# A change to a kernel

A Trainium2 kernel in raw Bass. Each change is traced through the code before it is run; then its result is given, and at the end why.

## The inputs

From the reference program:

~~~python
kernel_name = 'mk_flamingo_gated_d2_seqx_r4_8e3410'
~~~

The reference program's inputs, by name, type and shape:

~~~text
x: float32 [16, 100, 256]
ctx_1024: float32 [16, 361, 256]
g_xattn: float32 [2]
g_ffn: float32 [2]
L0_xattn_wq: float32 [256, 256]
L0_xattn_bq: float32 [256]
L0_xattn_wk: float32 [256, 256]
L0_xattn_bk: float32 [256]
L0_xattn_wv: float32 [256, 256]
L0_xattn_bv: float32 [256]
L0_xattn_wo: float32 [256, 256]
L0_xattn_bo: float32 [256]
L0_xattn_w1: float32 [256, 1024]
L0_xattn_b1: float32 [1024]
L0_xattn_w2: float32 [1024, 256]
L0_xattn_b2: float32 [256]
L0_xattn_g1: float32 [256]
L0_xattn_be1: float32 [256]
L0_xattn_g2: float32 [256]
L0_xattn_be2: float32 [256]
L0_ffn_gate_w: float32 [256, 8]
L0_ffn_gate_b: float32 [8]
L0_ffn_w1: float32 [8, 256, 512]
L0_ffn_b1: float32 [8, 512]
L0_ffn_w2: float32 [8, 256, 512]
L0_ffn_b2: float32 [8, 512]
L0_ffn_wg: float32 [8, 512, 512]
L0_ffn_bg: float32 [8, 512]
L0_ffn_w3: float32 [8, 512, 256]
L0_ffn_b3: float32 [8, 256]
L1_xattn_Wq_w: float32 [256, 256]
L1_xattn_Wq_b: float32 [256]
L1_xattn_Wk_w: float32 [256, 256]
L1_xattn_Wk_b: float32 [256]
L1_xattn_Wv_w: float32 [256, 256]
L1_xattn_Wv_b: float32 [256]
L1_xattn_Wo_w: float32 [256, 256]
L1_xattn_Wo_b: float32 [256]
L1_ffn_norm_scale: float32 [256]
L1_ffn_wg: float32 [256, 16]
L1_ffn_bg: float32 [16]
L1_ffn_w1: float32 [16, 256, 512]
L1_ffn_b1: float32 [16, 512]
L1_ffn_w2: float32 [16, 256, 256]
L1_ffn_b2: float32 [16, 256]
~~~

## The kernel

This version passes the check below. Parts that the changes do not touch are left out, as marked.

~~~python
from contextlib import ExitStack
import concourse.bass as bass
from concourse import mybir
ALU = mybir.AluOpType
ACT = mybir.ActivationFunctionType
F32 = mybir.dt.float32
BF16 = mybir.dt.bfloat16
I32 = mybir.dt.int32
U32 = mybir.dt.uint32
AX = mybir.AxisListType
P = 128
NT, TQ, D = 16, 100, 256
NK = 361
KCH = [(0, 121), (121, 121), (242, 119)]
KMAX = 121
H, HD = 16, 16
KD = D // P
DFF = 1024
FD = DFF // P
QUAD = 4
NQ = NT // QUAD
N4 = QUAD * TQ
NTOK = NT * TQ
PADK = 3 * KMAX
EPS = 1e-5
# ... lines 26 to 31 left out
CNT = NTOK // P + 1
C_ID, C_TRI, C_ONE, C_MASK, C_PE, C_HALF = 0, 128, 256, 384, 392, 393
C_THR, C_IOTA, C_REV0, C_REV1 = 394, 394 + CNT, 394 + CNT + 72, 394 + CNT + 80
C_N = C_REV1 + 16
A_U, A_UT = 36864, 30720
A_KT, A_CT = A_U - 4 * NK, A_U - 8 * NK
A_QT, A_QB, A_VP, A_W4, A_BC = 27520, 24320, 21248, 19200, 17408
A_PT = 17408 - 1200
A_W1 = A_PT - 4096
A_E = 17408 - 4800
A_XN = E1 * W1
A_NS = A_XN + NT * D
# ... lines 44 to 46 left out
    def __init__(self, eng, sem):
        self.eng, self.sem, self.base, self.n = eng, sem, 0, 0
    def begin(self, base):
        self.base, self.n = base, 0
    def __call__(self, ins):
        self.n += 1
        ins.then_inc(self.sem, 1)
        self.eng.wait_ge(self.sem, self.base + self.n)
def build(nc, a, out):
    with ExitStack() as ctx:
        def sb(name, shape, dt=F32):
            return ctx.enter_context(nc.sbuf_tensor(name, shape, dt))
        sems = {}
        def sem(name):
            if name not in sems:
                sems[name] = ctx.enter_context(nc.semaphore(name))
            return sems[name]
        PS = ctx.enter_context(nc.psum_tensor("PS", [P, 8, 512], F32))
        AR = sb("arena", [P, E0 * W0])
        X = sb("X", [P, NT, D])
        CST = sb("consts", [P, C_N])
        COLS = sb("bias_cols", [P, 16])
        TG = sb("tanh_gates", [P, 4])
        BR0 = sb("bias_rows0", [P, 3 * F0 + D], BF16)
        BR1 = sb("bias_rows1", [P, 2 * F1 + D], BF16)
        WORK = sb("work", [P, 4096])
        ST6 = sb("bn_stats", [P, NT, 6])
        MV = sb("mean_var", [P, NT, 2])
        RS = sb("rstd", [P, NT])
        NMX = sb("neg_max", [P, H])
        SUM = sb("exp_sum", [P, 4, 2])
        RCP = sb("exp_rcp", [P, 4, 2])
        TMP = sb("tmp_row", [P, 2, D])
        AT = sb("attn_t", [P, 2, KD * TQ])
        MXH = sb("head_max", [P, TQ])
        SMH = sb("head_sum", [P, 3, TQ])
        GW = sb("gate_w", [P, KD, 16 + 8])
        GB = sb("gate_b", [P, 16 + 8])
        GATE = sb("gates", [P, 4, NT])
        SLOT = sb("slots", [P, 4, NT], U32)
        EBI = sb("block_expert", [P, NB1], I32)
        OHB = sb("block_onehot", [P, NB1], BF16)
        OHX = sb("onehot_rows", [P, 4, P], BF16)
        XS = [nc.dram_tensor("pairs_x0", (NB0 * P, D), F32, kind="Internal").ap(),
              nc.dram_tensor("pairs_x1", (NB1 * P, D), F32, kind="Internal").ap()]
        YS = [nc.dram_tensor("pairs_y0", (NB0 * P, D), F32, kind="Internal").ap(),
              nc.dram_tensor("pairs_y1", (NB1 * P, D), F32, kind="Internal").ap()]
        IDN = CST[:, C_ID:C_ID + P]
        def ar(off, *shape):
            n = 1
            for s in shape:
                n *= s
            v = AR[:, off:off + n]
            if len(shape) == 2:
                v = v.rearrange("p (a b) -> p a b", b=shape[1])
            elif len(shape) == 3:
                v = v.rearrange("p (a b c) -> p a b c", b=shape[1], c=shape[2])
            elif len(shape) == 4:
                v = v.rearrange("p (a b c d) -> p a b c d", b=shape[1], c=shape[2], d=shape[3])
            return v
        U = ar(A_U, NT, D)
        UT = ar(A_UT, KD, NTOK)
        QT = ar(A_QT, KD, NTOK)
        CT = [ar(A_CT + 722 * i, KD, NK) for i in range(2)]
        KT = [ar(A_KT + 722 * i, KD, NK) for i in range(2)]
        VP = [ar(A_VP + 1536 * i, 3, 2, D) for i in range(2)]
        QB = [ar(A_QB + 1600 * i, KD, 8, TQ) for i in range(2)]
        PT = [ar(A_PT + 600 * i, 2, 3 * TQ) for i in range(2)]
        HT = ar(A_QT - 0, FD, N4)
        WQ, WK, WV, WO = [ar(A_W4 + 512 * i, KD, D) for i in range(4)]
        W1S, W2S = ar(A_W1, KD, DFF), ar(A_W1 + 2048, FD, D)
        BC = [ar(A_BC + D * i, D) for i in range(7)]
        EH = [ar(A_E + 1600 * i, QUAD, QUAD * TQ) for i in range(3)]
        XN = ar(A_XN, NT, D)
        NSC = ar(A_NS, D)
        ATV = [AT[:, i, :].rearrange("p (k t) -> p k t", k=KD) for i in range(2)]
        def wk(off, n):
            return WORK[:, off:off + n]
        ZERO = wk(3072, D)
        PB = [wk(2 * PADK * i, 2 * PADK).rearrange("p (j k) -> p j k", j=2) for i in range(4)]
# ... lines 127 to 129 left out
            def load(dst, src, name):
                sp.dma_start(dst, src).then_inc(sem(name), 16)
            def wload(dst, src, name, k):
                load(dst, src.rearrange("(k p) n -> p k n", k=k), name)
            def expert0(e, name):
                o = e * W0
                wload(ar(o, KD, F0), a["L0_ffn_w1"][e], name, KD)
                wload(ar(o + 1024, KD, F0), a["L0_ffn_w2"][e], name, KD)
                wload(ar(o + 2048, 4, F0), a["L0_ffn_wg"][e], name, 4)
                wload(ar(o + 4096, 4, D), a["L0_ffn_w3"][e], name, 4)
            def expert1(e, name):
                o = e * W1
                wload(ar(o, KD, 2 * F1), a["L1_ffn_w1"][e], name, KD)
                wload(ar(o + 1024, 2, D), a["L1_ffn_w2"][e], name, 2)
            def ctx_tile(b, par, s):
                load(CT[par], a["ctx_t"][b].rearrange("(k p) s -> p k s", k=KD), s)
# ... lines 146 to 167 left out
            def attn_ctx(l):
                with sp.Fori(0, (NT - 2) // 2) as r:
                    for h in range(2):
                        sp.wait_ge(sem(f"v_done{l}"), 6 * r + 3 * (h + 1))
                        ctx_tile(2 * r + h + 2, h, f"in_ct{h}" + ("" if l == 0 else "b"))
# ... lines 173 to 191 left out
                def rows(t, i):
                    return t[bass.ds(i * P, P), :]
                for i in range(2):
                    load(xin[:, i * D:(i + 1) * D], rows(XS[l], i), f"in_blk{l}_{i}")
                def fetch(i, par):
                    sp.wait_ge(sem(f"xt_done{l}"), i + 1)
                    load(xin[:, par * D:(par + 1) * D], rows(XS[l], i + 2), f"in_blk{l}_{par}")
                def store(i, par):
                    sp.wait_ge(sem(f"y_ready{l}"), i + 1)
                    load(rows(YS[l], i), yb[:, par * D:(par + 1) * D], f"y_out{l}_{par}")
# ... lines 202 to 233 left out
        def _(pool):
# ... lines 235 to 239 left out
            def rstd(n, t0=0, nt=NT):
                pool.wait_ge(sem("ln_var"), n)
                r = RS[0:TQ, t0:t0 + nt]
                nc.gpsimd.tensor_tensor(r, r, CST[0:TQ, C_HALF:C_HALF + 1].to_broadcast([TQ, nt]),
                                        ALU.pow).then_inc(sem("ln_rstd"), 1)
            def blockdiag(l, b, par, wait):
                if wait:
                    pool.wait_ge(sem(f"s_done{l}"), (8 if l == 0 else 3) * (b - 1))
                for c in range(KD):
                    q = QT[:, c, bass.ds(b * TQ, TQ)].rearrange("p (a t) -> p a t", a=1)
                    m = CST[:, C_MASK:C_MASK + 8].unsqueeze(2)
                    nc.gpsimd.tensor_tensor(QB[par][:, c], q.to_broadcast([P, 8, TQ]),
                                            m.to_broadcast([P, 8, TQ]), ALU.mult).then_inc(sem(f"qb_done{l}"), 1)
            def scatter(l, top, src):
                pool.wait_ge(sem(f"slots_ready{l}"), 1)
                pool.wait_ge(sem(f"xs_zeroed{l}"), 16)
                for t in range(NT):
                    for k in range(top):
                        nc.gpsimd.indirect_dma_start(
                            out=XS[l], out_offset=bass.IndirectOffsetOnAxis(ap=SLOT[0:TQ, k, t:t + 1], axis=0),
                            in_=src[0:TQ, t, :], in_offset=None).then_inc(sem(f"scattered{l}"), 16)
# ... lines 261 to 293 left out
            def head_weights(b, par, wait, more):
                for ch, (k0, kn) in enumerate(KCH):
                    pool.wait_ge(sem("rcp_done1"), 3 * b + ch + 1)
                    e = EH[ch][0:kn].rearrange("p a (h t) -> p (a h) t", h=QUAD)
                    r = SMH[0:kn, ch, :].rearrange("p (a t) -> p a t", a=1)
                    nc.gpsimd.tensor_tensor(e, e, r.to_broadcast([kn, H, TQ]), ALU.mult).then_inc(sem("p_done1"), 1)
                    if ch == 1 and more:
                        blockdiag(1, b + 2, par, wait)
            blockdiag(1, 0, 0, False)
# ... lines 303 to 307 left out
            head_weights(NT - 1, 1, False, False)
            rstd(12)
            rstd(13)
            scatter(1, TOP1, XN)
            gather(1, TOP1, NB1)
        @block.scalar
        def _(act):
            act.wait_ge(sem("in_gates"), 16)
            nc.scalar.activation(TG[:], TG[:], ACT.Tanh).then_inc(sem("tg_ready"), 1)
            act.wait_ge(sem("in_cols"), 16)
            def t_evac(n, g, c, bank):
                act.wait_ge(sem("tr_done"), 2 * NQ * n + KD * g + c + 1)
                nc.scalar.activation(UT[:, c, g * N4:(g + 1) * N4], PS[:, bank, 0:N4],
                                     ACT.Identity).then_inc(sem("tr_evac"), 1)
            def transposes(n):
                for g in range(NQ):
                    for c in range(KD):
                        t_evac(n, g, c, (KD * g + c) % 4)
            def k_evac(l, b, par, m):
                act.wait_ge(sem(f"k_done{l}"), 2 * b + m + 1)
                nc.scalar.activation(KT[par][:, m, :], PS[:, 7 if l == 0 else 6 + m, 0:NK], ACT.Identity,
                                     bias=COLS[:, (2 if l == 0 else 14) + m:(3 if l == 0 else 15) + m]
                                     ).then_inc(sem(f"k_evac{l}"), 1)
            def o_evac(l, b, par):
                per = 8 if l == 0 else 3
                act.wait_ge(sem(f"pv_done{l}"), per * (b + 1))
                src = PS[:, 6, 0:KD * TQ] if l == 0 else PS[:, 4:6, 0:TQ]
                dst = AT[:, par, :] if l == 0 else ATV[par]
                nc.scalar.activation(dst, src, ACT.Identity).then_inc(sem(f"o_evac{l}"), 1)
            transposes(0)
            def pt_evac(b, g, wait):
                n = 8 * b + g
                act.wait_ge(sem("t_done"), n + 1)
                if wait:
                    act.wait_ge(sem("pv_done0"), n - 1)
                nc.scalar.activation(PT[g % 2][0:KMAX], PS[0:KMAX, 4:6, 0:3 * TQ],
                                     ACT.Identity).then_inc(sem("pt_evac"), 1)
            def attn0(b, par, first, last):
                for g in range(8):
                    if g == 3 and not first:
                        o_evac(0, b - 1, 1 - par)
                    if g >= 2:
                        pt_evac(b, g - 2, not first or g >= 4)
                    elif not first:
                        pt_evac(b - 1, 6 + g, True)
                    if g in (4, 5) and not last:
                        k_evac(0, b + 1, 1 - par, g - 4)
                    n = 8 * b + g
                    act.wait_ge(sem("mx_done"), n + 1)
                    if not (first and g < 4):
                        act.wait_ge(sem("t_done"), n - 3)
                    for j in range(2):
                        ins = nc.scalar.activation(PB[g % 4][0:TQ, j, 0:NK], PS[0:TQ, 2 * (g % 2) + j, 0:NK], ACT.Exp,
                                                   bias=NMX[0:TQ, 2 * g + j:2 * g + j + 1],
                                                   accum_out=SUM[0:TQ, g % 4, j:j + 1])
                    ins.then_inc(sem("exp_done"), 1)
            act.wait_ge(sem("pb_zeroed"), 1)
            k_evac(0, 0, 0, 0)
            k_evac(0, 0, 0, 1)
            attn0(0, 0, True, False)
            with act.Fori(0, (NT - 2) // 2) as r:
                for h in range(2):
                    attn0(2 * r + h + 1, 1 - h, False, False)
            attn0(NT - 1, 1, False, True)
            pt_evac(NT - 1, 6, True)
            pt_evac(NT - 1, 7, True)
            o_evac(0, NT - 1, 1)
            for q in range(NQ):
                for c in range(KD):
                    t_evac(1, q, c, 6 + c)
                for f in range(FD):
                    act.wait_ge(sem("h_done"), FD * q + f + 1)
                    if q and f == 0:
                        act.wait_ge(sem("f_done"), QUAD * q)
                    nc.scalar.activation(HT[:, f, :], PS[:, f % 4, 0:N4], ACT.Relu,
                                         bias=COLS[:, 4 + f:5 + f]).then_inc(sem("h_evac"), 1)
            transposes(2)
            def gate_exp(l, top):
                act.wait_ge(sem(f"top_ready{l}"), 1)
                nc.scalar.activation(GATE[0:TQ, 0:top], GATE[0:TQ, 0:top], ACT.Exp).then_inc(sem(f"gate_exp{l}"), 1)
            gate_exp(0, TOP0)
            za, zt, s = wk(1024, 512), wk(2048, 512), wk(2560, 512)
            def xt_evac(l, i, par):
                act.wait_ge(sem(f"xt_done{l}"), i + 1)
                nc.scalar.activation(wk(512 + par * D, D), PS[:, 4, 0:D], ACT.Identity).then_inc(sem(f"xt_evac{l}"), 1)
            def y_evac(l, i, par, wait):
                act.wait_ge(sem(f"y_done{l}"), i + 1)
                if wait is not None:
                    act.wait_ge(sem(f"y_out{l}_{par}"), wait)
                nc.scalar.activation(wk(3584 + par * D, D), PS[:, 3, 0:D], ACT.Identity).then_inc(sem(f"y_ready{l}"), 1)
            def blocks0(i, par, first, last, yw):
                act.wait_ge(sem("a_done"), i + 1)
                nc.scalar.activation(za, PS[:, 0, :], ACT.Identity).then_inc(sem("a_copied"), 1)
                if not first:
                    act.wait_ge(sem("st_done"), i)
                    nc.scalar.activation(wk(3072, 512), PS[:, 6, :], ACT.Identity).then_inc(sem("st_evac"), 1)
                if not last:
                    xt_evac(0, i + 1, 1 - par)
                act.wait_ge(sem("zt_done"), i + 1)
                nc.scalar.activation(zt, PS[:, 5, :], ACT.Identity).then_inc(sem("zt_evac"), 1)
                if not first:
                    y_evac(0, i - 1, 1 - par, yw)
                act.wait_ge(sem("g_done"), i + 1)
                nc.scalar.activation(s, PS[:, 2, :], ACT.Silu).then_inc(sem("s_ready"), 1)
            xt_evac(0, 0, 0)
            blocks0(0, 0, True, False, None)
            blocks0(1, 1, False, False, None)
            blocks0(2, 0, False, False, None)
            R0 = (NB0 - 4) // 2
            with act.Fori(0, R0) as r:
                for h in range(2):
                    blocks0(2 * r + 3 + h, 1 - h, False, False, 16 * (r + 1))
            for i in range(2 * R0 + 3, NB0):
                blocks0(i, i % 2, False, i == NB0 - 1, 16 * ((i - 1) // 2))
            act.wait_ge(sem("st_done"), NB0)
            nc.scalar.activation(wk(3072, 512), PS[:, 6, :], ACT.Identity).then_inc(sem("st_evac"), 1)
            y_evac(0, NB0 - 1, (NB0 - 1) % 2, 16 * ((NB0 - 1) // 2))
            transposes(3)
            def attn1(b, par, first, last):
                for ch, (k0, kn) in enumerate(KCH):
                    if ch == 0 and not last:
                        k_evac(1, b + 1, 1 - par, 0)
                        k_evac(1, b + 1, 1 - par, 1)
                    if ch == 2 and not first:
                        o_evac(1, b - 1, 1 - par)
                    act.wait_ge(sem("sub_done1"), 12 * b + 4 * ch + 4)
                    nc.scalar.activation(EH[ch][0:kn], EH[ch][0:kn], ACT.Exp).then_inc(sem("exp_done1"), 1)
            k_evac(1, 0, 0, 0)
            k_evac(1, 0, 0, 1)
            attn1(0, 0, True, False)
            with act.Fori(0, (NT - 2) // 2) as r:
                for h in range(2):
                    attn1(2 * r + h + 1, 1 - h, False, False)
            attn1(NT - 1, 1, False, True)
            o_evac(1, NT - 1, 1)
            transposes(4)
            gate_exp(1, TOP1)
            def blocks1(i, par, xt, st, yw):
                if xt:
                    xt_evac(1, i + 1, 1 - par)
                act.wait_ge(sem("a_min"), i + 1)
                nc.scalar.activation(wk(1280, D), wk(1024, D), ACT.Sigmoid, scale=1.702).then_inc(sem("sig_ready"), 1)
                if yw is not None:
                    y_evac(1, i - 2, par, yw)
                if st:
                    act.wait_ge(sem("st_done1"), i)
                    nc.scalar.activation(wk(3072, D), PS[:, 6, 0:D], ACT.Identity).then_inc(sem("st_evac1"), 1)
            xt_evac(1, 0, 0)
            blocks1(0, 0, True, False, None)
            blocks1(1, 1, True, True, None)
            for i in (2, 3):
                blocks1(i, i % 2, True, True, 0)
            R1 = (NB1 - 5) // 2
            with act.Fori(0, R1) as r:
                for h in range(2):
                    blocks1(2 * r + 4 + h, h, True, True, 16 * (r + 1))
            for i in range(2 * R1 + 4, NB1):
                blocks1(i, i % 2, i + 1 < NB1, True, 16 * ((i - 2) // 2))
            y_evac(1, NB1 - 2, NB1 % 2, 16 * ((NB1 - 2) // 2))
            act.wait_ge(sem("st_done1"), NB1)
            nc.scalar.activation(wk(3072, D), PS[:, 6, 0:D], ACT.Identity).then_inc(sem("st_evac1"), 1)
            y_evac(1, NB1 - 1, (NB1 - 1) % 2, 16 * ((NB1 - 1) // 2))
        @block.vector
        def _(dve):
            link = Chain(dve, sem("v_chain"))
            dve.wait_ge(sem("in_const"), 16)
            dve.wait_ge(sem("in_x"), 16)
            def stats(t, src):
                nc.vector.bn_stats(ST6[0:TQ, t, :], src[0:TQ, t, :]).then_inc(sem("bn_done"), 1)
            def variance(t0, nt):
                st = ST6[0:TQ, t0:t0 + nt]
                me, mo, m2e, m2o = (st[:, :, c] for c in (1, 4, 2, 5))
                mean, dif, rs = MV[0:TQ, t0:t0 + nt, 0], MV[0:TQ, t0:t0 + nt, 1], RS[0:TQ, t0:t0 + nt]
                link(nc.vector.tensor_tensor(mean, me, mo, ALU.add))
                link(nc.vector.tensor_scalar(mean, mean, 0.5, None, ALU.mult))
                link(nc.vector.tensor_tensor(dif, me, mo, ALU.subtract))
                link(nc.vector.scalar_tensor_tensor(out=dif, in0=dif, scalar=0.25, in1=dif, op0=ALU.mult, op1=ALU.mult))
                link(nc.vector.tensor_tensor(rs, m2e, m2o, ALU.add))
                link(nc.vector.scalar_tensor_tensor(out=dif, in0=rs, scalar=1.0 / D, in1=dif, op0=ALU.mult, op1=ALU.add))
                nc.vector.tensor_scalar(rs, dif, EPS, None, ALU.add).then_inc(sem("ln_var"), 1)
            def apply(q, src, gamma=None, beta=None):
                for t in range(q * QUAD, (q + 1) * QUAD):
                    ins = nc.vector.tensor_scalar(U[0:TQ, t, :], src[0:TQ, t, :], MV[0:TQ, t, 0:1],
                                                  RS[0:TQ, t:t + 1], ALU.subtract, ALU.mult)
                if gamma is not None:
                    link(ins)
                    v = U[0:TQ, q * QUAD:(q + 1) * QUAD, :]
                    link(nc.vector.tensor_tensor(v, v, gamma[0:TQ].unsqueeze(1).to_broadcast([TQ, QUAD, D]), ALU.mult))
                    ins = nc.vector.tensor_tensor(v, v, beta[0:TQ].unsqueeze(1).to_broadcast([TQ, QUAD, D]), ALU.add)
                ins.then_inc(sem("ln_out"), 1)
            def norm(bn, rstd, src, gamma=None, beta=None):
                dve.wait_ge(sem("bn_done"), bn)
                variance(0, NT)
                dve.wait_ge(sem("ln_rstd"), rstd)
                for q in range(NQ):
                    apply(q, src, gamma, beta)
            def q_evac(l):
                for i in range(2 * NQ):
                    g, m = i // 2, i % 2
                    dve.wait_ge(sem(f"q_done{l}"), i + 1)
                    c = (0 if l == 0 else 12) + m
                    nc.vector.tensor_scalar(QT[:, m, g * N4:(g + 1) * N4], PS[:, 4 + i % 4, 0:N4],
                                            COLS[:, c:c + 1], None, ALU.add).then_inc(sem(f"q_evac{l}"), 1)
            def v_evac(l, b, par, c):
                kn = KCH[c][1]
                dve.wait_ge(sem(f"v_done{l}"), 3 * b + c + 1)
                bank = 7 if l == 0 else 6 + c % 2
                ps = PS[0:kn, bank, 0:D].rearrange("p (a j d) -> p a j d", j=2, d=HD)
                bv = BC[0][0:kn].rearrange("p (a j d) -> p a j d", j=2, d=HD)
                for j in range(2):
                    v = VP[par][0:kn, c, j, :].rearrange("p (a j d) -> p a j d", j=2, d=HD)
                    ins = nc.vector.tensor_tensor(v[:, :, j, :], ps[:, :, j, :], bv[:, :, j, :], ALU.add)
                ins.then_inc(sem(f"v_evac{l}"), 1)
            with dve.Fori(0, NT) as t:
                stats(t, X)
            norm(NT, 1, X)
            dve.wait_ge(sem("in_cols"), 16)
            q_evac(0)
            ch0 = Chain(dve, sem("attn_chain0"))
            def p_norm(b, g, ch):
                dve.wait_ge(sem("exp_done"), 8 * b + g + 1)
                ch(nc.vector.reciprocal(RCP[0:TQ, g % 4, :], SUM[0:TQ, g % 4, :]))
                for j in range(2):
                    v = PB[g % 4][0:TQ, j, 0:NK]
                    ins = nc.vector.tensor_scalar(v, v, RCP[0:TQ, g % 4, j:j + 1], None, ALU.mult)
                ins.then_inc(sem("p_done"), 1)
            def wo_add0(b, par):
                dve.wait_ge(sem("wo_done0"), b + 1)
                nc.vector.tensor_tensor(TMP[0:TQ, par, :], PS[0:TQ, 7, 0:D], BC[1][0:TQ], ALU.add).then_inc(
                    sem("wo_evac0"), 1)
                dve.wait_ge(sem("wo_evac0"), b + 1)
                u = U[0:TQ, b, :]
                nc.vector.tensor_tensor(u, u, TMP[0:TQ, par, :], ALU.add).then_inc(sem("wo_added0"), 1)
                dve.wait_ge(sem("wo_added0"), b + 1)
                stats(b, U)
            def attn0(b, par, first, last, ch):
                for g in range(8):
                    n = 8 * b + g
                    dve.wait_ge(sem("s_done0"), n + 1)
                    nc.vector.tensor_reduce(NMX[0:TQ, 2 * g:2 * g + 2], PS[0:TQ, 2 * (g % 2):2 * (g % 2) + 2, 0:NK],
                                            axis=AX.X, op=ALU.max, negate=True).then_inc(sem("mx_done"), 1)
                    if g > 0 or not first:
                        p_norm(*((b, g - 1) if g else (b - 1, 7)), ch)
                    if g == 0 and not first:
                        v_evac(0, b, par, 2)
                    if g == 3 and not first:
                        wo_add0(b - 1, 1 - par)
                    if g in (6, 7) and not last:
                        v_evac(0, b + 1, 1 - par, g - 6)
            dve.wait_ge(sem("in_bc"), 16 * 7)
            dve.wait_ge(sem("vp_zeroed"), 2)
            for c in range(3):
                v_evac(0, 0, 0, c)
            attn0(0, 0, True, False, ch0)
            with dve.Fori(0, (NT - 2) // 2) as r:
# ... lines 563 to 605 left out
            def route(l, top, E, nb, stride, logit_ps):
                NE = NT * E
# ... lines 608 to 610 left out
                L, SC, M, A, B, C, POS = (wk(o * 256, NE) for o in range(7))
                OH = [wk((7 + k) * 256, NE) for k in range(top)]
# ... lines 613 to 632 left out
                        else:
                            link(ins)
                link(nc.vector.tensor_copy(RS[0:TQ], GATE[0:TQ, 0, :]))
                nc.vector.tensor_tensor(GATE[0:TQ, 0:top], GATE[0:TQ, 0:top], RS[0:TQ].unsqueeze(1).to_broadcast([TQ, top, NT]),
                                        ALU.subtract).then_inc(sem(f"top_ready{l}"), 1)
                dve.wait_ge(sem(f"gate_exp{l}"), 1)
                link(nc.vector.tensor_reduce(RS[0:TQ], GATE[0:TQ, 0:top].rearrange("p k t -> p t k"), axis=AX.X, op=ALU.add))
                link(nc.vector.reciprocal(RS[0:TQ], RS[0:TQ]))
                link(nc.vector.tensor_scalar(RS[0:TQ], RS[0:TQ], TG[0:TQ, 2 + l:3 + l], None, ALU.mult))
                link(nc.vector.tensor_tensor(GATE[0:TQ, 0:top], GATE[0:TQ, 0:top], RS[0:TQ].unsqueeze(1).to_broadcast([TQ, top, NT]), ALU.mult))
                dve.wait_ge(sem(f"rank_done{l}"), 1)
                link(nc.vector.tensor_copy(C, PS[:, 1, 0:NE]))
                src, dst = C, A
                s = 1
                while s < NT:
                    link(nc.vector.tensor_tensor(dst[:, s * E:NE], src[:, s * E:NE], src[:, 0:NE - s * E], ALU.add))
                    link(nc.vector.tensor_copy(dst[:, 0:s * E], src[:, 0:s * E]))
                    src, dst = dst, (B if dst is A else A)
                    s *= 2
                cnt = src[:, NE - E:NE]
                link(nc.vector.tensor_tensor(POS, src, C, ALU.subtract))
                link(nc.vector.tensor_tensor(POS[0:TQ], POS[0:TQ], PS[0:TQ, 0, 0:NE], ALU.add))
                big = wk(11 * 256, 1040)
                cmp = big[:, 0:E * CNT].rearrange("p (e c) -> p e c", c=CNT)
                link(nc.vector.tensor_tensor(cmp, cnt.unsqueeze(2).to_broadcast([P, E, CNT]),
                                             CST[:, C_THR:C_THR + CNT].unsqueeze(1).to_broadcast([P, E, CNT]), ALU.is_gt))
                NBK, S1, S2 = (SC[:, o * E:(o + 1) * E] for o in range(3))
                link(nc.vector.tensor_reduce(NBK, cmp, axis=AX.X, op=ALU.add))
                src, dst, s = NBK, S1, 1
                while s < E:
                    link(nc.vector.tensor_tensor(dst[:, s:E], src[:, s:E], src[:, 0:E - s], ALU.add))
                    link(nc.vector.tensor_copy(dst[:, 0:s], src[:, 0:s]))
                    src, dst = dst, (S2 if dst is S1 else S1)
                    s *= 2
                link(nc.vector.tensor_tensor(dst, src, NBK, ALU.subtract))
                link(nc.vector.tensor_scalar(dst, dst, float(P), None, ALU.mult))
                link(nc.vector.tensor_tensor(v3(POS), v3(POS), dst[0:TQ].unsqueeze(1).to_broadcast([TQ, NT, E]), ALU.add))
                for k in range(top):
                    link(nc.vector.tensor_tensor(OH[k][0:TQ], OH[k][0:TQ], POS[0:TQ], ALU.mult))
                    link(nc.vector.tensor_reduce(RS[0:TQ], v3(OH[k]), axis=AX.X, op=ALU.add))
                    link(nc.vector.tensor_copy(SLOT[0:TQ, k, :], RS[0:TQ]))
                be = big[:, 0:nb * E].rearrange("p (i e) -> p i e", e=E)
                link(nc.vector.tensor_tensor(be, src.unsqueeze(1).to_broadcast([P, nb, E]),
                                             CST[:, C_IOTA:C_IOTA + nb].unsqueeze(2).to_broadcast([P, nb, E]), ALU.is_le))
                ebf = M[:, 0:nb]
                link(nc.vector.tensor_reduce(ebf, be, axis=AX.X, op=ALU.add))
                link(nc.vector.tensor_scalar(ebf, ebf, float(E - 1), None, ALU.min))
                link(nc.vector.tensor_scalar(OHB[:, 0:nb], ebf, CST[:, C_PE:C_PE + 1], None, ALU.is_equal))
                link(nc.vector.tensor_scalar(EBI[:, 0:nb], ebf, float(stride), None, ALU.mult))
                nc.vector.tensor_copy(L[0:TQ, 0:1], RS[0:TQ, 0:1]).then_inc(sem(f"slots_ready{l}"), 1)
            route(0, TOP0, E0, NB0, W0, PS[:, 6, 0:NT * E0])
            def onehot(l, i, slot, done):
                if done is not None:
                    dve.wait_ge(sem(f"y_done{l}"), done)
                nc.vector.tensor_copy(OHX[0:96, slot, :], OHB[0:96, bass.ds(i, 1)].to_broadcast([96, P])).then_inc(
                    sem(f"oh_ready{l}"), 1)
            def blocks0(i, par, more):
                dve.wait_ge(sem("ab_done0"), i + 1)
                dve.wait_ge(sem("a_copied"), i + 1)
                nc.vector.tensor_tensor(wk(1536, 512), wk(1024, 512), PS[:, 1, :], ALU.mult).then_inc(sem("z_ready"), 1)
                if more:
                    onehot(0, i + 1, 1 - par, i)
            onehot(0, 0, 0, None)
            onehot(0, 1, 1, None)
            blocks0(0, 0, False)
            R = (NB0 - 2) // 2
            with dve.Fori(0, R) as r:
                for h in range(2):
                    blocks0(2 * r + h + 1, 1 - h, True)
            for i in range(2 * R + 1, NB0):
                blocks0(i, i % 2, i + 1 < NB0)
            def combine(l, top):
                for t in range(NT):
                    for k in range(top):
                        n = t * top + k
                        dve.wait_ge(sem(f"y_back{l}_{n % 8}"), 16 * (n // 8 + 1))
                        nc.vector.scalar_tensor_tensor(out=X[0:TQ, t, :], in0=wk(1024 + (n % 8) * D, D)[0:TQ],
                                                       scalar=GATE[0:TQ, k, t:t + 1], in1=X[0:TQ, t, :],
                                                       op0=ALU.mult, op1=ALU.add).then_inc(sem(f"y_used{l}"), 1)
                        dve.wait_ge(sem(f"y_used{l}"), n + 1)
                    if l == 0:
                        stats(t, X)
            combine(0, TOP0)
            nc.vector.memset(TMP[:, 0, 0:1], 0.0).then_inc(sem("e0_all_done"), 1)
            norm(5 * NT, 11, X)
            q_evac(1)
            ch1 = Chain(dve, sem("attn_chain1"))
            def head_sum(b, c):
                kn = KCH[c][1]
                dve.wait_ge(sem("exp_done1"), 3 * b + c + 1)
                e = EH[c][0:kn].rearrange("p a (h t) -> p t (a h)", h=QUAD)
                nc.vector.tensor_reduce(SMH[0:kn, c, :], e, axis=AX.X, op=ALU.add).then_inc(sem("hsum_done1"), 1)
                dve.wait_ge(sem("hsum_done1"), 3 * b + c + 1)
                nc.vector.reciprocal(SMH[0:kn, c, :], SMH[0:kn, c, :]).then_inc(sem("rcp_done1"), 1)
            def wo_add1(b, par):
                dve.wait_ge(sem("wo_done1"), b + 1)
                nc.vector.tensor_tensor(TMP[0:TQ, par, :], PS[0:TQ, 7, 0:D], BC[1][0:TQ], ALU.add).then_inc(
                    sem("wo_evac1"), 1)
                dve.wait_ge(sem("wo_evac1"), b + 1)
                x = X[0:TQ, b, :]
                nc.vector.scalar_tensor_tensor(out=x, in0=TMP[0:TQ, par, :], scalar=TG[0:TQ, 1:2], in1=x,
                                               op0=ALU.mult, op1=ALU.add).then_inc(sem("wo_added1"), 1)
                dve.wait_ge(sem("wo_added1"), b + 1)
                stats(b, X)
            def attn1(b, par, first, last):
                for c, (k0, kn) in enumerate(KCH):
                    n = 3 * b + c
                    dve.wait_ge(sem("s_done1"), n + 1)
                    s4 = PS[0:kn, 0:4, 0:N4].rearrange("p a (h t) -> p a h t", h=QUAD)
                    nc.vector.tensor_reduce(MXH[0:kn], s4.rearrange("p a h t -> p t a h"), axis=AX.XY,
                                            op=ALU.max).then_inc(sem("hmax_done1"), 1)
                    dve.wait_ge(sem("hmax_done1"), n + 1)
                    if not first:
                        dve.wait_ge(sem("pv_done1"), 3 * (b - 1) + c + 1)
                    for bk in range(4):
                        ins = nc.vector.tensor_tensor(EH[c][0:kn, bk, :].rearrange("p (h t) -> p h t", h=QUAD), s4[:, bk],
                                                      MXH[0:kn].unsqueeze(1).to_broadcast([kn, QUAD, TQ]), ALU.subtract)
                        ins.then_inc(sem("sub_done1"), 1)
                    if c or not first:
                        head_sum(*((b, c - 1) if c else (b - 1, 2)))
                    if c == 0 and not first:
                        v_evac(1, b, par, 2)
                    if c == 1 and not last:
                        v_evac(1, b + 1, 1 - par, 0)
                        v_evac(1, b + 1, 1 - par, 1)
                    if c == 2 and not first:
                        wo_add1(b - 1, 1 - par)
            dve.wait_ge(sem("in_w4b"), 16 * 6)
            dve.wait_ge(sem("vp_zeroed"), 4)
            for c in range(3):
                v_evac(1, 0, 0, c)
            attn1(0, 0, True, False)
            with dve.Fori(0, (NT - 2) // 2) as r:
                for h in range(2):
                    attn1(2 * r + h + 1, 1 - h, False, False)
            attn1(NT - 1, 1, False, True)
            head_sum(NT - 1, 2)
            wo_add1(NT - 1, 1)
            dve.wait_ge(sem("bn_done"), 6 * NT)
            variance(0, NT)
            dve.wait_ge(sem("ln_rstd"), 12)
            RS2, var = SMH[0:TQ, 0, 0:NT], MV[0:TQ, :, 1]
            link(nc.vector.tensor_copy(RS2, RS[0:TQ]))
            link(nc.vector.tensor_tensor(var, var, RS2, ALU.mult))
            link(nc.vector.tensor_tensor(var, var, RS2, ALU.mult))
            for q in range(NQ):
                for t in range(q * QUAD, (q + 1) * QUAD):
                    ins = nc.vector.tensor_scalar(U[0:TQ, t, :], X[0:TQ, t, :], MV[0:TQ, t, 0:1], RS[0:TQ, t:t + 1],
                                                  ALU.subtract, ALU.mult)
                ins.then_inc(sem("ln_out"), 1)
            dve.wait_ge(sem("ln_out"), 6 * NQ)
            nc.vector.tensor_scalar(RS[0:TQ], var, EPS, None, ALU.add).then_inc(sem("ln_var"), 1)
            link(nc.vector.scalar_tensor_tensor(out=X[0:TQ], in0=U[0:TQ], scalar=TG[0:TQ, 3:4], in1=X[0:TQ],
                                                op0=ALU.mult, op1=ALU.add))
            dve.wait_ge(sem("ln_rstd"), 13)
            dve.wait_ge(sem("in_nsc"), 16)
            with dve.Fori(0, NT) as t:
                nc.vector.scalar_tensor_tensor(out=XN[0:TQ, t, :], in0=U[0:TQ, t, :], scalar=RS[0:TQ, bass.ds(t, 1)],
                                               in1=NSC[0:TQ], op0=ALU.mult, op1=ALU.mult).then_inc(sem("xn_out"), 1)
            dve.wait_ge(sem("xn_out"), NT)
            route(1, TOP1, E1, NB1, W1, PS[:, 6, 0:NT * E1])
            for i in range(4):
                onehot(1, i, i, None)
            ch = Chain(dve, sem("blk_chain1"))
            def blocks1(i, par, slot, done, ch):
                dve.wait_ge(sem("ab_done1"), i + 1)
                nc.vector.tensor_scalar(wk(1024, D), PS[:, par, 0:D], 7.0, None, ALU.min).then_inc(sem("a_min"), 1)
                dve.wait_ge(sem("a_min"), i + 1)
                nc.vector.tensor_scalar(wk(1536, D), PS[:, par, D:2 * D], 7.0, -7.0, ALU.min, ALU.max).then_inc(
                    sem("b_clip"), 1)
                dve.wait_ge(sem("b_clip"), i + 1)
                ch(nc.vector.scalar_tensor_tensor(out=wk(1792, D), in0=wk(1536, D), scalar=1.0, in1=wk(1024, D),
                                                  op0=ALU.add, op1=ALU.mult))
                dve.wait_ge(sem("sig_ready"), i + 1)
                nc.vector.tensor_tensor(wk(2560 + par * D, D), wk(1792, D), wk(1280, D), ALU.mult).then_inc(sem("s_ready1"), 1)
                if slot is not None:
                    onehot(1, i + 2, slot, done)
            blocks1(0, 0, None, None, ch)
            blocks1(1, 1, None, None, ch)
            R = (NB1 - 4) // 4
            with dve.Fori(0, R) as r:
                ch.begin(4 * r + 2)
                for h in range(4):
                    i = 4 * r + h + 2
                    blocks1(i, h % 2, h, i - 1, ch)
            ch.begin(4 * R + 2)
            for i in range(4 * R + 2, NB1):
                blocks1(i, i % 2, (i + 2) % 4 if i + 2 < NB1 else None, i - 1, ch)
            combine(1, TOP1)
            nc.vector.memset(TMP[:, 0, 0:1], 0.0).then_inc(sem("x_final"), 1)
        @block.tensor
        def _(pe):
            mm = nc.tensor.matmul
            pe.wait_ge(sem("in_const"), 16)
            def transposes(n, src, ready, per_quad, quads=range(NQ), b0=0, banks=4):
                for g in quads:
                    pe.wait_ge(sem(ready), per_quad(g))
                    for c in range(KD):
                        i = KD * g + c
                        if i >= banks:
                            pe.wait_ge(sem("tr_evac"), 2 * NQ * n + i - banks + 1)
                        for j in range(QUAD):
                            ins = nc.tensor.transpose(PS[:, b0 + i % banks, j * TQ:(j + 1) * TQ],
                                                      src[0:TQ, g * QUAD + j, c * P:(c + 1) * P], IDN[0:TQ, 0:TQ])
                        ins.then_inc(sem("tr_done"), 1)
            def q_proj(l, n):
                for i in range(2 * NQ):
                    g, m = i // 2, i % 2
                    if m == 0:
                        pe.wait_ge(sem("tr_evac"), 2 * NQ * n + 2 * (g + 1))
                    if i >= 4:
                        pe.wait_ge(sem(f"q_evac{l}"), i - 3)
                    for k in range(KD):
                        ins = mm(PS[:, 4 + i % 4, 0:N4], WQ[:, k, m * P:(m + 1) * P], UT[:, k, g * N4:(g + 1) * N4],
                                 start=(k == 0), stop=(k == KD - 1))
                    ins.then_inc(sem(f"q_done{l}"), 1)
            def k_proj(l, par, m):
                for k in range(KD):
                    ins = mm(PS[:, 7 if l == 0 else 6 + m, 0:NK], WK[:, k, m * P:(m + 1) * P], CT[par][:, k, :],
                             start=(k == 0), stop=(k == KD - 1))
                ins.then_inc(sem(f"k_done{l}"), 1)
            def v_proj(l, par, c):
                k0, kn = KCH[c]
                for k in range(KD):
                    ins = mm(PS[0:kn, 7 if l == 0 else 6 + c % 2, 0:D], CT[par][:, k, k0:k0 + kn], WV[:, k, :],
                             start=(k == 0), stop=(k == KD - 1))
                ins.then_inc(sem(f"v_done{l}"), 1)
            def wo_proj(l, b, par):
                pe.wait_ge(sem(f"o_evac{l}"), b + 1)
                for k in range(KD):
                    ins = mm(PS[0:TQ, 7, 0:D], ATV[par][:, k, :], WO[:, k, :], start=(k == 0), stop=(k == KD - 1))
                ins.then_inc(sem(f"wo_done{l}"), 1)
            transposes(0, U, "ln_out", lambda g: g + 1)
            pe.wait_ge(sem("in_w4"), 16 * 4)
            q_proj(0, 0)
            def scores0(b, par, g, first):
                n = 8 * b + g
                if g == 0:
                    pe.wait_ge(sem("qb_done0"), 2 * (b + 1))
                    pe.wait_ge(sem("k_evac0"), 2 * (b + 1))
                if not (first and g < 2):
                    pe.wait_ge(sem("exp_done"), n - 1)
                for j in range(2):
                    h = 2 * g + j
                    ins = mm(PS[0:TQ, 2 * (g % 2) + j, 0:NK], QB[par][:, h // 8, h % 8, :], KT[par][:, h // 8, :],
                             start=True, stop=True)
                ins.then_inc(sem("s_done0"), 1)
            def p_transpose(b, g, first):
                n = 8 * b + g
                pe.wait_ge(sem("p_done"), n + 1)
                pe.wait_ge(sem("pt_evac"), n)
                for j in range(2):
                    for c in range(3):
                        ins = nc.tensor.transpose(PS[0:KMAX, 4 + j, c * TQ:(c + 1) * TQ],
                                                  PB[g % 4][0:TQ, j, c * KMAX:(c + 1) * KMAX], IDN[0:TQ, 0:TQ])
                ins.then_inc(sem("t_done"), 1)
            def values0(b, par, g):
                n = 8 * b + g
                pe.wait_ge(sem("pt_evac"), n + 1)
                if g == 0:
                    pe.wait_ge(sem("v_evac0"), 3 * (b + 1))
                    pe.wait_ge(sem("o_evac0"), b)
                q, c8 = g % 4, g // 4
                for j in range(2):
                    for c, (k0, kn) in enumerate(KCH):
                        ins = mm(PS[32 * q:32 * q + 32, 6, c8 * TQ:(c8 + 1) * TQ], VP[par][0:kn, c, j, 32 * g:32 * g + 32],
                                 PT[g % 2][0:kn, j, c * TQ:(c + 1) * TQ], start=(j == 0 and c == 0), stop=(j == 1 and c == 2))
                ins.then_inc(sem("pv_done0"), 1)
            def proj_piece0(b, par, i, first):
# ... lines 902 to 910 left out
                else:
                    pe.wait_ge(sem("k_evac0"), 2 * b + 2)
                    pe.wait_ge(sem("v_evac0"), 3 * b + i - 2)
                    v_proj(0, par, i - 2)
            def attn0(b, par, first, last, ctw):
                for g in range(8):
                    scores0(b, par, g, first)
                    if g >= 2:
                        p_transpose(b, g - 2, first)
                    elif not first:
                        p_transpose(b - 1, 6 + g, first)
                    if g == 0 and not first:
                        proj_piece0(b, par, 4, None)
                    if g == 3 and not first:
                        pe.wait_ge(sem("v_evac0"), 3 * (b + 1))
                        wo_proj(0, b - 1, 1 - par)
                    if g >= 4 and not last:
                        if g == 4:
                            pe.wait_ge(sem(f"in_ct{1 - par}"), ctw)
# ... lines 930 to 976 left out
            def logits(l, n, E):
# ... lines 978 to 987 left out
                M = wk(2 * 256, NT * E)
# ... lines 989 to 993 left out
            def x_transpose(l, i, par, w):
                pe.wait_ge(sem(f"in_blk{l}_{par}"), w)
                for c in range(KD):
                    ins = nc.tensor.transpose(PS[:, 4, c * P:(c + 1) * P], wk(par * D + c * P, P), IDN)
                ins.then_inc(sem(f"xt_done{l}"), 1)
            def row(o, n):
                return AR[:, bass.ds(o, n)]
            def expert_of(i, E, stride):
                return pe.value_load(EBI[0:1, bass.ds(i, 1)], min_val=0, max_val=(E - 1) * stride)
            def y_proj(l, off, nk, o3, br, brc, par):
                mm(PS[:, 3, 0:D], OHX[0:96, par, :], br[0:96, brc:brc + D], start=True, stop=False)
                for k in range(nk):
                    ins = mm(PS[:, 3, 0:D], wk(3072 + k * P, P), row(off + o3 + k * D, D), start=False, stop=(k == nk - 1))
                ins.then_inc(sem(f"y_done{l}"), 1)
            def ab0(i, par, first):
                off = expert_of(i, E0, W0)
                pe.wait_ge(sem("xt_evac0"), i + 1)
                pe.wait_ge(sem("oh_ready0"), i + 1)
                if not first:
                    pe.wait_ge(sem("z_ready"), i)
                for m in range(2):
                    mm(PS[:, m, :], OHX[0:96, par, :], BR0[0:96, m * F0:(m + 1) * F0], start=True, stop=False)
                    for k in range(KD):
                        ins = mm(PS[:, m, :], wk(512 + par * D + k * P, P), row(off + m * 1024 + k * F0, F0),
                                 start=False, stop=(k == KD - 1))
                    ins.then_inc(sem("a_done" if m == 0 else "ab_done0"), 1)
            def t4(src, bank, name, waits):
                for s_, v in waits:
                    pe.wait_ge(sem(s_), v)
                for k in range(4):
                    ins = nc.tensor.transpose(PS[:, bank, k * P:(k + 1) * P], wk(src + k * P, P), IDN)
                ins.then_inc(sem(name), 1)
            def blocks0(i, par, first, last, w):
                ab0(i, par, first)
                if not first:
                    t4(2560, 6, "st_done", [("s_ready", i)])
                if not last:
                    x_transpose(0, i + 1, 1 - par, w)
                t4(1536, 5, "zt_done", [("z_ready", i + 1)])
# ... lines 1033 to 1048 left out
            R = (NB0 - 2) // 2
# ... lines 1050 to 1062 left out
            def scores1(b, par, c, first):
                k0, kn = KCH[c]
                n = 3 * b + c
                if c == 0:
                    pe.wait_ge(sem("qb_done1"), 2 * (b + 1))
                    pe.wait_ge(sem("k_evac1"), 2 * (b + 1))
                for bk in range(4):
                    if c or not first:
                        pe.wait_ge(sem("sub_done1"), 4 * n - 3 + bk)
                    q = QB[par][:, bk // 2, (bk % 2) * 4:(bk % 2) * 4 + 4, :].rearrange("p h t -> p (h t)")
                    ins = mm(PS[0:kn, bk, 0:N4], KT[par][:, bk // 2, k0:k0 + kn], q, start=True, stop=True)
                ins.then_inc(sem("s_done1"), 1)
            def values1(b, par, c):
# ... lines 1076 to 1080 left out
                for g in range(8):
                    q, c8 = g % 4, g // 4
                    for j in range(2):
                        h = 2 * g + j
                        ins = mm(PS[32 * q:32 * q + 32, 4 + c8, 0:TQ], VP[par][0:kn, c, j, 32 * g:32 * g + 32],
                                 EH[c][0:kn, h // 4, (h % 4) * TQ:(h % 4 + 1) * TQ],
                                 start=(c == 0 and j == 0), stop=(c == 2 and j == 1), skip_group_check=True)
                ins.then_inc(sem("pv_done1"), 1)
            def attn1(b, par, first, last, ctw):
                for c in range(3):
                    scores1(b, par, c, first)
                    if not first:
                        values1(b - 1, 1 - par, c)
                    if c == 0 and not last:
                        pe.wait_ge(sem(f"in_ct{1 - par}b"), ctw)
                        pe.wait_ge(sem("v_evac1"), 3 * (b + 1))
                        k_proj(1, 1 - par, 0)
                        k_proj(1, 1 - par, 1)
                    if c == 1 and not last:
                        pe.wait_ge(sem("k_evac1"), 2 * (b + 2))
                        v_proj(1, 1 - par, 0)
                        v_proj(1, 1 - par, 1)
                    if c == 2 and not last:
                        pe.wait_ge(sem("v_evac1"), 3 * (b + 1) + 1)
                        v_proj(1, 1 - par, 2)
                    if c == 2 and not first:
                        pe.wait_ge(sem("v_evac1"), 3 * (b + 1) + (0 if last else 2))
                        wo_proj(1, b - 1, 1 - par)
            pe.wait_ge(sem("in_ct0b"), 16)
# ... lines 1110 to 1125 left out
            pe.wait_ge(sem("wo_evac1"), NT - 1)
# ... lines 1127 to 1129 left out
            def ab1(i, par, slot, first):
                off = expert_of(i, E1, W1)
                pe.wait_ge(sem("xt_evac1"), i + 1)
                pe.wait_ge(sem("oh_ready1"), i + 1)
                if not first:
                    pe.wait_ge(sem("b_clip"), i - 1)
                mm(PS[:, par, :], OHX[0:96, slot, :], BR1[0:96, 0:2 * F1], start=True, stop=False)
                for k in range(KD):
                    ins = mm(PS[:, par, :], wk(512 + par * D + k * P, P), row(off + k * 512, 512), start=False,
                             stop=(k == KD - 1))
                ins.then_inc(sem("ab_done1"), 1)
            def st1(i, par):
                pe.wait_ge(sem("s_ready1"), i + 1)
                for k in range(2):
                    ins = nc.tensor.transpose(PS[:, 6, k * P:(k + 1) * P], wk(2560 + par * D + k * P, P), IDN)
                ins.then_inc(sem("st_done1"), 1)
            def y1(i, slot):
                off = expert_of(i, E1, W1)
                pe.wait_ge(sem("st_evac1"), i + 1)
                y_proj(1, off, 2, 1024, BR1, 2 * F1, slot)
# ... lines 1150 to 1157 left out
            R = (NB1 - 4) // 4
# ... lines 1159 to 1189 left out
def kernel(**inputs):
# ... lines 1191 to 1196 left out
    def cols(v):
        return v.reshape(-1, P).T
# ... lines 1199 to 1214 left out
    for n, v in arrays.items():
        v = np.ascontiguousarray(v)
        feed["in_" + n] = v
        aps[n] = nc.dram_tensor("in_" + n, v.shape, mybir.dt.from_np(v.dtype), kind="ExternalInput").ap()
    out = nc.dram_tensor("out_0", (NT, TQ, D), F32, kind="ExternalOutput").ap()
# ... lines 1220 to 1223 left out
~~~

## The check

Each version is built for the chip and then run in the instruction-level simulator with its race detector on. The run must end, and the outputs must be finite and agree with the reference within bounds. A version can fail by a data race, a semaphore race, a deadlock, NaN or inf, wrong values, a read of memory that it has not written, or a refusal by the build. The simulator fills memory that was never written with NaN and refuses most reads of bytes that still belong to an earlier tile.

## Change 1, to the kernel above

~~~diff
--- before.py
+++ after.py
@@ -425,13 +425,13 @@
             transposes(3)
             def attn1(b, par, first, last):
                 for ch, (k0, kn) in enumerate(KCH):
-                    if ch == 0 and not last:
-                        k_evac(1, b + 1, 1 - par, 0)
-                        k_evac(1, b + 1, 1 - par, 1)
                     if ch == 2 and not first:
                         o_evac(1, b - 1, 1 - par)
                     act.wait_ge(sem("sub_done1"), 12 * b + 4 * ch + 4)
                     nc.scalar.activation(EH[ch][0:kn], EH[ch][0:kn], ACT.Exp).then_inc(sem("exp_done1"), 1)
+                    if ch == 0 and not last:
+                        k_evac(1, b + 1, 1 - par, 0)
+                        k_evac(1, b + 1, 1 - par, 1)
             k_evac(1, 0, 0, 0)
             k_evac(1, 0, 0, 1)
             attn1(0, 0, True, False)
@@ -750,11 +750,11 @@
                         ins.then_inc(sem("sub_done1"), 1)
                     if c or not first:
                         head_sum(*((b, c - 1) if c else (b - 1, 2)))
-                    if c == 0 and not first:
-                        v_evac(1, b, par, 2)
                     if c == 1 and not last:
                         v_evac(1, b + 1, 1 - par, 0)
                         v_evac(1, b + 1, 1 - par, 1)
+                    if c == 2 and not last:
+                        v_evac(1, b + 1, 1 - par, 2)
                     if c == 2 and not first:
                         wo_add1(b - 1, 1 - par)
             dve.wait_ge(sem("in_w4b"), 16 * 6)
~~~

### Trace

1. The diff.
- Hunk 1, ScalarE `attn1`: both `k_evac(1, b+1, 1-par, m)` move behind the chunk-0 `Exp`. Touches `k_done1`, `k_evac1`, `sub_done1`, `exp_done1`, banks 6 and 7, `KT[1-par]`, `EH[0]`.
- Hunk 2, VectorE `attn1`: `v_evac(1, b, par, 2)` at c=0 becomes `v_evac(1, b+1, 1-par, 2)` at c=2, ahead of `wo_add1`. Touches `v_done1`, `v_evac1`, bank 6, `VP[1-par][:, 2]`.

2. Counts. The prologue gives `v_evac1` = 3. Tile b now adds three: 3(b+2) after tile b, 48 after b=14, none at b=15. The old total was 3 + 15·2 + 15 = 48 as well, in the same index order. `k_evac1` keeps 2(b+2) after tile b.

3. Does hunk 1 close a cycle? The chunk-0 `Exp` of tile b needs `sub_done1 >= 12b+4`. That needs `s_done1 >= 3b+1` and, for b>0, `pv_done1 >= 3(b-1)+1`, from `scores1(b,0)` and `values1(b-1,0)`. Both stand on TensorE before `k_proj`. `scores1(b,0)` needs `k_evac1 >= 2(b+1)`, given in tile b-1. TensorE at c=1 waits `k_evac1 >= 2(b+2)`: 4, 18, 32 for b=0, 7, 14. ScalarE reaches those evacuations once VectorE has done the c=0 subtracts, which do not depend on TensorE's c=1. The waits of `values1` are left out (lines 1076 to 1080); it reads tile b-1's data, whose producers lie earlier.

4. Does hunk 2 close a cycle? The moved call waits `v_done1 >= 3(b+1)+3`: 6, 27, 48. TensorE's `v_proj(1, 1-par, 2)` at c=2 comes after `scores1(b,2)`, `values1(b-1,2)` and `v_evac1 >= 3(b+1)+1`, given at VectorE's c=1. Then `wo_proj` waits `v_evac1 >= 3(b+1)+2`, also from c=1, and `o_evac1 >= b`. ScalarE's `o_evac(1, b-1)` needs only `pv_done1 >= 3b`. Nothing ahead of `v_proj` needs VectorE past the moved call. `head_sum(b,1)` before it needs `exp_done1 >= 3b+2`; ScalarE gets there after `k_done1`, which needs `v_evac1 >= 3(b+1)` from tile b-1. The chain ends.

5. Bank 6 at the moved read: bank `6 + 2 % 2` = 6. Writer `v_proj(...,2)` is covered by the `v_done1` wait. The next writer is `k_proj(m=0)` of tile b+1, behind `v_evac1 >= 3(b+2)`, the moved call's own increment. ScalarE's read of bank 6 in `k_evac` precedes it through `k_evac1 >= 2(b+2)` before `v_proj`. `wo_proj` writes bank 7, a different bank.

6. Bank 7: does `k_proj(m=1)` of tile b+1 overwrite what `wo_add1(b-1)` still reads? `wo_proj(1, b-1)` writes `PS[0:TQ, 7, 0:D]` at c=2 of tile b; `wo_add1` reads it and increments `wo_evac1`. In tile b+1 at c=0 TensorE waits on `in_ct..b` and `v_evac1 >= 3(b+2)`, then `k_proj` writes `PS[:, 6+m, 0:NK]`, bank 7 for m=1.
In the old order, increment 3(b+2) came from `v_evac(1, b+1, ., 2)` at c=0 of tile b+1, after `dve.wait_ge(sem("wo_evac1"), b)` in `wo_add1(b-1)`; it carried the completion of the bank-7 read. Now it comes before `wo_add1(b-1)`. With b=1: `v_evac1` reaches 9, and only then VectorE waits `wo_done1 >= 1` and reads bank 7.

7. Does another printed wait cover it? TensorE's waits in tile 2 before `k_proj`:
- `qb_done1 >= 6`: `blockdiag(1, 2)` is issued in `head_weights(0)` at ch=1, after `rcp_done1 >= 2`, from tile 0.
- `k_evac1 >= 6`: ScalarE tile 1, chunk 0.
- `sub_done1 >= 21..24`: subtracts of tile 1, c=2, before `wo_add1(0)`.
- `in_ct`: `attn_ctx` waits on `v_done` only.
- `v_evac1 >= 9`: step 6.
None follows the bank-7 read. The only printed TensorE wait on `wo_evac1` is after the loop.

8. `values1(1, ., 0)` also stands before that `k_proj`; its waits are left out. Its printed operands are `EH[0]` of tile 1, finished by `head_weights` after `rcp_done1 >= 4` from `head_sum(1,0)` at tile 1, c=1, and `VP[1]` chunk 0, written in tile 0. Every producer lies before `wo_add1(0)`. On the printed lines the TensorE write and the VectorE read of bank 7 are unordered for b=1 to 13. The Trainium skill, "PSUM — Partial Sum Buffer", states that two engines on one bank and quadrant at once collide, with wrong data for the reader.

9. Remaining: the write to `VP[1-par][:, 2]`. Its earlier reader `values1(b-1,2)` precedes `v_proj(...,2)`, and that page says matmuls complete in program order, so `v_done1` covers it. `KT[1-par]` was last read by `scores1(b-1,2)`, before `k_proj`, and is covered the same way by `k_done1`. At b=15, `wo_proj` waits 48, which is reached.

10. Weighing: no deadlock appears and the counts agree. The one fault found is the lost ordering between `wo_add1(b-1)` reading bank 7 and `k_proj(m=1)` of tile b+1 writing it, first at b=1. An unseen wait in `values1` is the only doubt. The forecast is a data race on PSUM bank 7.

Verdict before the run: it fails with a data race (chance of passing: 10 in 100).

### Result

The version failed with a data race.

~~~text
PsumBankConflict: PSUM bank conflict (core 0): PE WRITE(PS) and the earlier DVE READ(PS) both use PSUM bank 7, partitions 0-31, and nothing orders them: the earlier instruction is DVE instruction #1166 and engine PE is only synchronized with DVE instructions through #1165.
Prior Instruction I-3294 : DVE TensorTensor wait:S[wo_done1]>=R[DVE_tmp_3220] out=[dt.float32@tmp_row_set:[[512, 100], [1, 256]]] in=[dt.float32@PS_set+3584:[[4096, 100], [1, 256]], dt.float32@arena_set+17664:[[40960, 100], [1, 256]]] op=AluOpType.add  update:S[wo_evac1]++1
Current Instruction I-6076 :  PE Matmult out=[dt.float32@PS_set+3584:[[4096, 128], [1, 361]]] in=[dt.float32@arena_set+34698:[[40960, 128], [1, 361]], dt.float32@arena_set+19840:[[40960, 128], [1, 128]]] start_tensor_calc=True stop_tensor_calc=False tile_size=(128, 128) tile_position=(0, 0) 
~~~

## Trying a fix

Steps 6 and 7 found it: #1166 is `wo_add1`'s bank-7 read; PE knows DVE only through #1165. Increment 3(b+2) must follow that read. Calling `v_evac` after `wo_add1` also protects tile 15's `wo_proj`, which waits for 48; a wait before `k_proj` would miss it.

~~~diff
--- before.py
+++ after.py
@@ -754,8 +754,8 @@
                         v_evac(1, b + 1, 1 - par, 0)
                         v_evac(1, b + 1, 1 - par, 1)
+                    if c == 2 and not first:
+                        wo_add1(b - 1, 1 - par)
                     if c == 2 and not last:
                         v_evac(1, b + 1, 1 - par, 2)
-                    if c == 2 and not first:
-                        wo_add1(b - 1, 1 - par)
             dve.wait_ge(sem("in_w4b"), 16 * 6)
             dve.wait_ge(sem("vp_zeroed"), 4)
~~~

VectorE waits `wo_evac1 >= b` inside `wo_add1` before the chunk-2 evacuation, so `v_evac1 >= 3(b+2)` again covers the bank-7 read. Counts stay the same. The new risk is a cycle, but `wo_proj` needs only `v_evac1 >= 3(b+1)+2` and `o_evac1 >= b`, both supplied without the moved call. Both hunks keep their earlier or later placement across ScalarE and tiles. The unseen waits of `values1` leave a small doubt. Chance of passing: 92 in 100.

The patched version passed the check.

The pass confirms that running `wo_add1` before the chunk-2 `v_evac` removes the reported conflict; the patched version was not run on a chip. It cures the fault and adds no wait. It gives up only the evacuation's place ahead of `wo_add1`. The try is wrong that tile 15's `wo_proj` needed this protection and that a wait before `k_proj` would miss it. In tile 15, `scores1` at c=1 already waits for `sub_done1` from 181 on. VectorE gives these counts in its c=0 subtracts, after it has passed the `wo_evac1` wait of `wo_add1(13)`. `wo_proj` comes later on TensorE, at c=2, so it was ordered without the patch. On the printed lines, only `k_proj(m=1)` lacked the ordering. The ScalarE hunk passed only together with the repaired one.

## Why change 1 failed

An instruction on one engine may write a PSUM bank in the quadrants that another engine reads only once a wait, direct or through a chain of waits, implies that the read has finished; the message itself asks for that ordering. Before the change, `v_evac1` reaching 3(b+2) implied it, because VectorE first passed its own `wo_evac1` wait in `wo_add1(b-1)`.

A chip would be exposed too. The Trainium skill, "PSUM — Partial Sum Buffer", states that such an overlap raises an error and gives the reader mostly wrong data.

The trace in hindsight. Steps 6 and 7 decided it, and both hold. Steps 3 and 8 rested on the left-out waits of `values1`, step 7 on the partly left-out call of `head_weights`. The message settles that doubt for the reported pair: no such wait orders it. The patched version keeps the ScalarE move and the chunk-2 `v_evac` at c=2, and its pass agrees with steps 3, 4, 5 and 9 in the simulator. The range b=1 to 13 for `k_proj` follows from the code alone; the message shows one pair.

To carry over. When an instruction that increments a semaphore moves earlier on its engine, list the reads it now jumps ahead of, and check what each waiter on that count goes on to write, the last tile's included. A write to memory that those reads use, which for PSUM means the same bank and quadrant, is a fault only if no other wait orders it after them.
